# A change to a kernel

A Trainium2 kernel in raw Bass. Each change is traced through the code before it is run; then its result is given, and at the end why.

## The inputs

From the reference program:

~~~python
kernel_name = 'mk_dlrm_tower_d1_rec_r8_270b8a'
~~~

The reference program's inputs, by name, type and shape:

~~~text
dense_ctx: float32 [2048, 16]
ids: int32 [2048, 27]
tbl_0: float32 [12500, 128]
tbl_1: float32 [1250, 128]
tbl_2: float32 [1250, 128]
tbl_3: float32 [125000, 128]
tbl_4: float32 [1250, 128]
tbl_5: float32 [1000, 128]
tbl_6: float32 [12500, 128]
tbl_7: float32 [1250, 128]
tbl_8: float32 [1250, 128]
tbl_9: float32 [12500, 128]
tbl_10: float32 [1250, 128]
tbl_11: float32 [1000, 128]
tbl_12: float32 [12500, 128]
tbl_13: float32 [12500, 128]
tbl_14: float32 [1250, 128]
tbl_15: float32 [1000, 128]
tbl_16: float32 [12500, 128]
tbl_17: float32 [1000, 128]
tbl_18: float32 [1000, 128]
tbl_19: float32 [12500, 128]
tbl_20: float32 [1250, 128]
tbl_21: float32 [12500, 128]
tbl_22: float32 [1250, 128]
tbl_23: float32 [1250, 128]
tbl_24: float32 [1000, 128]
tbl_25: float32 [1000, 128]
tbl_26: float32 [1000, 128]
W_top1: float32 [367, 512]
b_top1: float32 [512]
W_top2: float32 [512, 256]
b_top2: float32 [256]
W_top3: float32 [256, 1]
~~~

## The kernel

This version passes the check below.

~~~python
import numpy as np
SAMPLES, DIM, FEATURES, DENSE = 2048, 128, 27, 16
TILE = 128
TILES = SAMPLES // TILE
UNIT_TILES = 2
UNIT = UNIT_TILES * TILE
UNITS = SAMPLES // UNIT
GROUPS, GROUP = 4, 32
HALF = GROUP // 2
PICKED_ROWS = {5: 1000, 11: 1000, 15: 1000, 17: 1000, 18: 1000, 24: 1000, 25: 1000, 26: 1000, 1: 1250, 2: 1250}
PICKED = list(PICKED_ROWS)
LAST_IN = range(1, UNITS)
GATHERED = [f for f in range(FEATURES) if f not in PICKED]
NP, NG = len(PICKED), len(GATHERED)
ORDER = GATHERED + PICKED[::-1]
CHUNKS = [-(-PICKED_ROWS[f] // 128) for f in PICKED]
FIRST = [sum(CHUNKS[:k]) for k in range(NP)]
ALL = sum(CHUNKS)
PICKS = [(u, k) for u in range(UNITS) for k in range(NP) if k < NP - 1 or u in LAST_IN]
BUNCHES = 2
BUNCH = max(CHUNKS) // BUNCHES
BUNCHES_IN_ALL = BUNCHES * len(PICKS)
FIRST_PICK = [sum(1 for v, _ in PICKS if v < u) for u in range(UNITS + 1)]
RING = 3
ID_SLOTS = 4
RAW = 4
SLOTS = 10
SKIPPED = 5
RUNS = 4
RUN = HALF * 2 // RUNS
SLOTS_BEFORE_LAST_RUN = 6
def bunches_in(n):
    u = n // UNIT_TILES + 1
    if u >= UNITS:
        return (0,) * SLOTS
    both = BUNCHES * (FIRST_PICK[u + 1] - FIRST_PICK[u])
    mine = both // 2 if n % UNIT_TILES else both - both // 2
    return tuple(int(slot != SKIPPED or mine == SLOTS) for slot in range(SLOTS))
SHIFTS = (FEATURES - 1) // 2
WRAPPED = FEATURES + SHIFTS
PARTS = 3
ANCHORS = FEATURES // PARTS
PAIRS = ANCHORS * SHIFTS
DENSE_IN = [11, 5, 0]
PART_ROWS = [PAIRS + d for d in DENSE_IN]
H1, H2 = 512, 256
H1C, H2C = H1 // 128, H2 // 128
MLP = H1C + H2C + 1
PER_BANK = 4
NB = -(-(NG + 1) // PER_BANK)
def gathered_in(n):
    return GATHERED if n // UNIT_TILES in LAST_IN else GATHERED + PICKED[-1:]
def bank_of(n, j):
    return j * PER_BANK, min(PER_BANK, len(gathered_in(n)) - j * PER_BANK)
def gathers_until(n, j):
    return sum(bank_of(m, j)[1] for m in range(n % 2, n + 1, 2))
TRIPS = [(2 * u, 2 * u + 2) for u in range(UNITS - 1)] + [(TILES - 2, TILES - 1), (TILES - 1, TILES)]
WHOLE = UNITS - 1
ROTATING = WHOLE - 1
ZT_TILES = 4
def results_in(n):
    u = n // 2 - 1
    if n % 2:
        return [(u, 2), (u, 3)] * (u >= 0) + [("pairs", n - 1)] + [(u, 4), (u, 5)] * (u >= 0)
    return [(u - 1, 6)] * (u >= 1) + [("pairs", n - 1)] * (n < TILES - 2) + [(u, 0), (u, 1)] * (n < TILES - 2)
RESULTS = [result for n in range(1, TILES - 1) for result in results_in(n)]
def first_layer_rows():
    rows = []
    dense = FEATURES * (FEATURES - 1) // 2
    for part in range(PARTS):
        for i in range(part * ANCHORS, (part + 1) * ANCHORS):
            for k in range(1, SHIFTS + 1):
                a, b = sorted((ORDER[i], ORDER[(i + k) % FEATURES]))
                rows.append(b * (b - 1) // 2 + a)
        rows += range(dense, dense + DENSE_IN[part])
        dense += DENSE_IN[part]
        rows += [-1] * (128 - PART_ROWS[part])
    return np.array(rows)
def row_numbers():
    return np.concatenate([n * np.arange(128)[:, None] + np.arange(n)[None, :] for n in CHUNKS], axis=1)
def build(nc, ids, picked_ids, tables, picked_tables, denseT, w1, b1, w2, b2, w3, ident_in, row_of_in, zeros_in, out):
    from contextlib import ExitStack
    import concourse.bass as bass
    from concourse import mybir
    from concourse.alu_op_type import AluOpType as ALU
    F32, F32R, I32, U32 = mybir.dt.float32, mybir.dt.float32r, mybir.dt.int32, mybir.dt.uint32
    ACT = mybir.ActivationFunctionType
    ctx = ExitStack()
    with ctx:
        def sb(name, shape, dt=F32):
            return ctx.enter_context(nc.sbuf_tensor(name, shape, dt))
        def pb(name, banks=1):
            return ctx.enter_context(nc.psum_tensor(name, [128, 512] if banks == 1 else [128, banks, 512], F32))
        def sem(name):
            return ctx.enter_context(nc.semaphore(name))
        ident = sb("ident", [128, 128])
        row_of = sb("row_of", [128, ALL])
        index = sb("index", [128, TILES, FEATURES], I32)
        ids_of = sb("ids_of", [128, ID_SLOTS, UNIT], I32)
        rows = sb("rows", [128, 2, NG + 1, DIM])
        hi = sb("hi", [128, ALL * DIM], F32R)
        lo = sb("lo", [128, ALL * DIM], F32R)
        onehot = sb("onehot", [128, RING, BUNCH, UNIT], F32R)
        pickedT = sb("pickedT", [128, 2, NP, UNIT])
        eT = sb("eT", [128, 2, TILE, FEATURES])
        pairs = sb("pairs", [128, WRAPPED, GROUP])
        packed = sb("packed", [128, FEATURES, SHIFTS])
        zT = sb("zT", [128, PARTS, ZT_TILES * TILE])
        w1s = sb("w1s", [128, PARTS, H1])
        w2s = sb("w2s", [128, H1C, H2])
        w3s = sb("w3s", [128, H2C])
        b1s = sb("b1s", [128, H1C])
        b2s = sb("b2s", [128, H2C])
        h1 = sb("h1", [128, H1C, UNIT])
        h2 = sb("h2", [128, H2C, UNIT])
        ys = sb("ys", [1, 2, UNIT])
        turned = pb("turned")
        dots = pb("dots", 2)
        pick = [pb(f"pick{k}") for k in range(2)]
        layer = [pb(f"layer{k}") for k in range(2)]
        numbers = pb("numbers")
        index_loaded = [sem("index_loaded_0"), sem("index_loaded_1"), sem("index_loaded_rest")]
        gathered = [[sem(f"gathered{k}_{j}") for j in range(NB)] for k in range(2)]
        ident_loaded, row_of_loaded, numbers_ready = sem("ident_loaded"), sem("row_of_loaded"), sem("numbers_ready")
        weights_loaded = sem("weights_loaded")
        table_loaded = [sem(f"table_loaded{k}") for k in range(NP)]
        ids_loaded = [sem(f"ids_loaded{k}") for k in range(ID_SLOTS)]
        hi_split, lo_split = sem("hi_split"), sem("lo_split")
        dots_cleared = sem("dots_cleared")
        turned_filled, turned_copied = sem("turned_filled"), sem("turned_copied")
        onehot_ready, onehot_used = sem("onehot_ready"), sem("onehot_used")
        pick_copied, picked_placed = sem("pick_copied"), sem("picked_placed")
        dots_filled, dots_regrouped = sem("dots_filled"), sem("dots_regrouped")
        pairs_packed = sem("pairs_packed")
        zturn_filled, zT_copied = sem("zturn_filled"), sem("zT_copied")
        dense_loaded = [sem(f"dense_loaded{k}") for k in range(2)]
        layer_filled, layer_copied = sem("layer_filled"), sem("layer_copied")
        y_stored = [sem(f"y_stored{k}") for k in range(2)]
        raw_halves = [pickedT[:, 1, :, :].rearrange("p f b -> p (f b)"), eT[:, 1, :, :].rearrange("p b f -> p (b f)")]
        def raw_of(k):
            half, at = raw_halves[k % RAW // 2], k % 2 * max(CHUNKS) * DIM
            return half[:, at:at + CHUNKS[k] * DIM]
        def chunks_of(k):
            return slice(FIRST[k] * DIM, (FIRST[k] + CHUNKS[k]) * DIM)
        def bunch(i):
            (u, k), part = PICKS[i // BUNCHES], i % BUNCHES
            n = CHUNKS[k] // BUNCHES
            return u, k, range(FIRST[k] + part * n, FIRST[k] + (part + 1) * n)
        def zT_columns(trip):
            t0, t1 = TRIPS[trip]
            return slice(t0 % ZT_TILES * TILE, (t0 % ZT_TILES + t1 - t0) * TILE)
        def turned_bank(n, j):
            return pick[1] if n >= TILES - 2 and (NB * (n - TILES + 2) + j) % 2 else turned
        def layer_place(trip, m):
            t0, t1 = TRIPS[trip]
            bank = (layer[RESULTS.index((trip, m)) % 2] if trip < ROTATING
                    else [layer[0], layer[1], pick[0]][(MLP * (trip - ROTATING) + m) % 3])
            return bank, (t1 - t0) * TILE
        def pairs_bank(n):
            return layer[RESULTS.index(("pairs", n)) % 2] if n < TILES - 3 else numbers
        all_tables = tables | {PICKED[-1]: picked_tables[-1].rearrange("p (c d) -> (p c) d", d=DIM)}
        block = ctx.enter_context(nc.Block())
        @block.gpsimd
        def _(pool):
            for n in range(TILES):
                if n < 3:
                    pool.wait_ge(index_loaded[n], 16)
                for a, f in enumerate(gathered_in(n)):
                    if n >= 2 and a % PER_BANK == 0:
                        pool.wait_ge(turned_filled, NB * (n - 2) + a // PER_BANK + 1)
                    pool.indirect_dma_start(
                        rows[:, n % 2, a, :], None, all_tables[f],
                        bass.IndirectOffsetOnAxis(ap=index[:, n, f:f + 1].bitcast(U32), axis=0),
                    ).then_inc(gathered[n % 2][a // PER_BANK], 16)
        @block.sync
        def _(sp):
            by_tile = ids.rearrange("(n p) f -> p n f", p=TILE)
            def load_ids(i):
                u, k = PICKS[i]
                if i >= ID_SLOTS:
                    sp.wait_ge(onehot_ready, BUNCHES * (i - ID_SLOTS + 1))
                sp.dma_start(ids_of[:, i % ID_SLOTS, :],
                             picked_ids[k:k + 1, u * UNIT:(u + 1) * UNIT].partition_broadcast(128)
                             .rearrange("p o b -> p (o b)")).then_inc(ids_loaded[i % ID_SLOTS], 16)
            def load_dense(u):
                if u >= 2:
                    sp.wait_ge(layer_filled, MLP * (u - 2) + H1C)
                at = 0
                for part, d in enumerate(DENSE_IN):
                    if d:
                        sp.dma_start(zT[PAIRS:PAIRS + d, part, u % 2 * UNIT:(u % 2 + 1) * UNIT],
                                     denseT[at:at + d, u * UNIT:(u + 1) * UNIT]).then_inc(dense_loaded[u % 2], 16)
                        at += d
            def store_y(trip):
                t0, t1 = TRIPS[trip]
                sp.wait_ge(layer_copied, MLP * (trip + 1))
                sp.dma_start(out[t0 * TILE:t1 * TILE, :].rearrange("b o -> o b"),
                             ys[:, trip % 2, 0:(t1 - t0) * TILE]).then_inc(y_stored[trip % 2], 16)
            sp.dma_start(index[:, 0, :], by_tile[:, 0, :]).then_inc(index_loaded[0], 16)
            load_ids(0)
            load_ids(1)
            sp.dma_start(index[:, 1, :], by_tile[:, 1, :]).then_inc(index_loaded[1], 16)
            for k in range(2, NP):
                if k < ID_SLOTS:
                    load_ids(k)
                elif k > ID_SLOTS:
                    load_ids(k - 1)
                if k >= RAW:
                    sp.wait_ge(lo_split, k - RAW + 1)
                sp.dma_start(raw_of(k), picked_tables[k]).then_inc(table_loaded[k], 16)
                if k == RAW - 1:
                    sp.dma_start(index[:, 2:TILES, :], by_tile[:, 2:TILES, :]).then_inc(index_loaded[2], 16)
            load_ids(NP - 1)
            sp.dma_start(w1s[:, :, :], w1.rearrange("(a r) n -> r a n", a=PARTS)).then_inc(weights_loaded, 16)
            sp.dma_start(w2s[:, :, :], w2.rearrange("(c p) n -> p c n", p=128)).then_inc(weights_loaded, 16)
            sp.dma_start(w3s[:, :], w3).then_inc(weights_loaded, 16)
            sp.dma_start(b1s[:, :], b1).then_inc(weights_loaded, 16)
            sp.dma_start(b2s[:, :], b2).then_inc(weights_loaded, 16)
            for part in range(1, PARTS):
                r = PART_ROWS[part]
                sp.dma_start(zT[r:128, part, :], zeros_in[0:128 - r, :]).then_inc(weights_loaded, 16)
            load_dense(0)
            load_dense(1)
            for i in range(NP, len(PICKS)):
                load_ids(i)
                u, k = PICKS[i]
                if k == NP // 2 and u >= 3:
                    store_y(u - 3)
                    load_dense(u - 1)
            load_dense(UNITS - 1)
            for trip in range(UNITS - 3, len(TRIPS)):
                store_y(trip)
            for k in range(2):
                sp.wait_ge(y_stored[k], 16 * len(range(k, len(TRIPS), 2)))
        @block.scalar
        def _(act):
            act.dma_start(row_of[:, :], row_of_in).then_inc(row_of_loaded, 16)
            act.dma_start(raw_of(0), picked_tables[0]).then_inc(table_loaded[0], 16)
            act.dma_start(raw_of(1), picked_tables[1]).then_inc(table_loaded[1], 16)
            act.dma_start(ident[:, :], ident_in).then_inc(ident_loaded, 16)
            def split_high(k):
                act.wait_ge(table_loaded[k], 16)
                nc.scalar.copy(hi[:, chunks_of(k)], raw_of(k)).then_inc(hi_split, 1)
            def copy_turned(n, j):
                if j == 0 and n >= 2:
                    act.wait_ge(dots_filled, RUNS * (n - 1))
                if j == 0 and n == 1:
                    act.wait_ge(lo_split, NP)
                act.wait_ge(turned_filled, NB * n + j + 1)
                a, fs = bank_of(n, j)
                nc.scalar.copy(eT[:, n % 2, :, a:a + fs],
                               turned_bank(n, j)[:, 0:fs * TILE].rearrange("p (f b) -> p b f", f=fs))\
                  .then_inc(turned_copied, 1)
            picks_seen = [0]
            def copy_picks(count):
                for i in range(picks_seen[0], picks_seen[0] + count):
                    u, k, _ = bunch(i)
                    if i % BUNCHES == BUNCHES - 1:
                        if u >= 2 and k == 0:
                            act.wait_ge(picked_placed, 2 * UNIT_TILES * (u - 1))
                        act.wait_ge(onehot_used, i + 1)
                        nc.scalar.copy(pickedT[:, u % 2, NP - 1 - k, :], pick[i // BUNCHES % 2][:, 0:UNIT])\
                          .then_inc(pick_copied, 1)
                picks_seen[0] += count
            def place_picked(n, part):
                u, t = n // UNIT_TILES, n % UNIT_TILES
                if n >= 2 and part == 0:
                    act.wait_ge(dots_filled, RUNS * (n - 1))
                if part == 0:
                    act.wait_ge(pick_copied, FIRST_PICK[u + 1])
                at, to = ((0 if u in LAST_IN else 1), NP // 2) if part == 0 else (NP // 2, NP)
                nc.scalar.copy(eT[:, n % 2, :, NG + at:NG + to],
                               pickedT[:, u % 2, at:to, t * TILE:(t + 1) * TILE].rearrange("p f b -> p b f"))\
                  .then_inc(picked_placed, 1)
            def pack(n):
                act.wait_ge(dots_regrouped, n + 1)
                if n >= 1:
                    act.wait_ge(zturn_filled, n)
                flat = pairs[:, :, :].rearrange("p j i -> p (j i)")
                by_anchor = bass.AP(flat.tensor, flat.offset + GROUP,
                                    [list(flat.ap[0]), [GROUP + 1, FEATURES], [GROUP, SHIFTS]])
                nc.scalar.copy(packed[:, :, :], by_anchor).then_inc(pairs_packed, 1)
            def copy_zT(n):
                act.wait_ge(zturn_filled, n + 1)
                if n >= ZT_TILES:
                    act.wait_ge(layer_filled, MLP * (n // 2 - 2) + H1C)
                at = n % ZT_TILES * TILE
                nc.scalar.copy(zT[0:PAIRS, :, at:at + TILE],
                               pairs_bank(n)[0:PAIRS, 0:PARTS * TILE].rearrange("p (a b) -> p a b", a=PARTS))\
                  .then_inc(zT_copied, 1)
            def copy_layer(trip, m):
                act.wait_ge(layer_filled, MLP * trip + m + 1)
                bank, n = layer_place(trip, m)
                if m < H1C:
                    op = nc.scalar.activation(h1[:, m, 0:n], bank[:, 0:n], ACT.Relu, bias=b1s[:, m:m + 1])
                elif m < H1C + H2C:
                    op = nc.scalar.activation(h2[:, m - H1C, 0:n], bank[:, 0:n], ACT.Relu,
                                              bias=b2s[:, m - H1C:m - H1C + 1])
                else:
                    if trip >= 2:
                        act.wait_ge(y_stored[trip % 2], 16 * (trip // 2))
                    op = nc.scalar.copy(ys[:, trip % 2, 0:n], bank[0:1, 0:n])
                op.then_inc(layer_copied, 1)
            act.wait_ge(row_of_loaded, 16)
            nc.scalar.copy(numbers[:, 0:ALL], row_of[:, :]).then_inc(numbers_ready, 1)
            split_high(0)
            split_high(1)
            for k in range(FIRST_PICK[1]):
                if k + 2 < NP:
                    split_high(k + 2)
                copy_picks(BUNCHES)
            act.wait_ge(weights_loaded, 16 * (PARTS + 4))
            for j in range(NB):
                copy_turned(0, j)
                copy_picks(bunches_in(0)[2 * j])
                copy_picks(bunches_in(0)[2 * j + 1])
                if j == 2:
                    place_picked(0, 0)
                elif j == 3:
                    place_picked(0, 1)
            for n in range(1, TILES - 2):
                u, b = n // 2 - 1, bunches_in(n)
                copy_turned(n, 0)
                copy_picks(b[0])
                copy_picks(b[1])
                copy_turned(n, 1)
                place_picked(n, 0)
                if u >= 0 and n % 2:
                    copy_layer(u, 2)
                    copy_layer(u, 3)
                elif u >= 1:
                    copy_layer(u - 1, 6)
                copy_picks(b[2])
                copy_picks(b[3])
                copy_turned(n, 2)
                place_picked(n, 1)
                copy_picks(b[4])
                copy_picks(b[5])
                copy_turned(n, 3)
                copy_picks(b[6])
                pack(n - 1)
                copy_picks(b[7])
                copy_picks(b[8])
                copy_zT(n - 1)
                copy_turned(n, 4)
                copy_picks(b[9])
                if u >= 0:
                    copy_layer(u, 4 if n % 2 else 0)
                    copy_layer(u, 5 if n % 2 else 1)
            n, u = TILES - 2, ROTATING
            copy_turned(n, 0)
            place_picked(n, 0)
            copy_turned(n, 1)
            place_picked(n, 1)
            copy_turned(n, 2)
            copy_layer(u - 1, 6)
            copy_turned(n, 3)
            copy_turned(n, 4)
            pack(n - 1)
            copy_zT(n - 1)
            copy_layer(u, 0)
            place_picked(n + 1, 0)
            copy_layer(u, 1)
            copy_turned(n + 1, 0)
            copy_layer(u, 2)
            pack(n)
            copy_layer(u, 3)
            copy_zT(n)
            copy_turned(n + 1, 1)
            copy_layer(u, 4)
            copy_layer(u, 5)
            place_picked(n + 1, 1)
            copy_turned(n + 1, 2)
            copy_layer(u, 6)
            copy_layer(WHOLE, 0)
            copy_turned(n + 1, 3)
            copy_turned(n + 1, 4)
            for m in range(1, 5):
                copy_layer(WHOLE, m)
            pack(n + 1)
            copy_layer(WHOLE, 5)
            copy_zT(n + 1)
            for m in range(6, MLP):
                copy_layer(WHOLE, m)
            for m in range(MLP):
                copy_layer(WHOLE + 1, m)
        @block.vector
        def _(dve):
            nc.vector.memset(dots[:, :, :], 0.0).then_inc(dots_cleared, 1)
            dve.wait_ge(numbers_ready, 1)
            def one_hots(i):
                u, k, chunks = bunch(i)
                n, at = len(chunks), i // BUNCHES
                if i % BUNCHES == 0:
                    dve.wait_ge(ids_loaded[at % ID_SLOTS], 16 * (at // ID_SLOTS + 1))
                if i >= RING:
                    dve.wait_ge(onehot_used, i - RING + 1)
                nc.vector.tensor_tensor(
                    onehot[:, i % RING, 0:n, :],
                    ids_of[:, at % ID_SLOTS, :].unsqueeze(1).to_broadcast([128, n, UNIT]),
                    numbers[:, chunks.start:chunks.stop].unsqueeze(2).to_broadcast([128, n, UNIT]),
                    ALU.is_equal).then_inc(onehot_ready, 1)
            def split_low(k):
                dve.wait_ge(hi_split, k + 1)
                part = chunks_of(k)
                nc.vector.tensor_tensor(lo[:, part], raw_of(k), hi[:, part].bitcast(F32),
                                        ALU.subtract).then_inc(lo_split, 1)
            def regroup(n):
                dve.wait_ge(dots_filled, RUNS * (n + 1))
                if n >= 1:
                    dve.wait_ge(pairs_packed, n)
                by_pair = dots[:, :, 0:HALF * FEATURES].rearrange("p h (q j) -> p j h q", q=HALF)
                nc.vector.transpose(pairs[:, 0:FEATURES, :].rearrange("p j (h q) -> p j h q", h=2), by_pair)
                nc.vector.transpose(pairs[:, FEATURES:WRAPPED, :].rearrange("p j (h q) -> p j h q", h=2),
                                    by_pair[:, 0:SHIFTS, :, :]).then_inc(dots_regrouped, 1)
            at = 0
            for k in range(NP):
                for part in range(BUNCHES if k < FIRST_PICK[1] else 0):
                    one_hots(at)
                    at += 1
                split_low(k)
            used = BUNCHES * FIRST_PICK[1]
            for n in range(TILES):
                used += sum(bunches_in(n))
                more = sum(bunches_in(n + 1)[0:SLOTS_BEFORE_LAST_RUN]) if n + 1 < TILES else 0
                while at < min(used + more + RING, BUNCHES_IN_ALL):
                    one_hots(at)
                    at += 1
                regroup(n)
        @block.tensor
        def _(pe):
            def turn_rows(n, j):
                pe.wait_ge(gathered[n % 2][j], 16 * gathers_until(n, j))
                if turned_bank(n, j) is pick[1]:
                    pe.wait_ge(pick_copied, len(PICKS))
                if n >= TILES - 2 and NB * n + j - 1 > NB * (TILES - 2):
                    pe.wait_ge(turned_copied, NB * n + j - 1)
                elif NB * n + j >= 1:
                    pe.wait_ge(turned_copied, min(NB * n + j, NB * (TILES - 2)))
                for c in range(bank_of(n, j)[1]):
                    op = nc.tensor.transpose(turned_bank(n, j)[:, c * TILE:(c + 1) * TILE],
                                             rows[:, n % 2, j * PER_BANK + c, :], ident[:, :])
                op.then_inc(turned_filled, 1)
            picks_done = [0]
            def picks(count):
                for i in range(picks_done[0], picks_done[0] + count):
                    u, k, chunks = bunch(i)
                    at = i // BUNCHES
                    bank = pick[at % 2]
                    if i % BUNCHES == 0 and at >= 2:
                        pe.wait_ge(pick_copied, at - 1)
                    if u <= 1 and i % BUNCHES == 0:
                        pe.wait_ge(lo_split, k + 1)
                    pe.wait_ge(onehot_ready, i + 1)
                    for c, chunk in enumerate(chunks):
                        part = slice(chunk * DIM, (chunk + 1) * DIM)
                        first = chunk == FIRST[k]
                        last = chunk == FIRST[k] + CHUNKS[k] - 1
                        nc.tensor.matmul(bank[:, 0:UNIT], hi[:, part], onehot[:, i % RING, c, :], start=first, stop=False)
                        op = nc.tensor.matmul(bank[:, 0:UNIT], lo[:, part], onehot[:, i % RING, c, :], start=False, stop=last)
                    op.then_inc(onehot_used, 1)
                picks_done[0] += count
            def dot_products(n, run):
                if run == 0:
                    pe.wait_ge(turned_copied, NB * (n + 1))
                    pe.wait_ge(picked_placed, 2 * (n + 1))
                    if n == 0:
                        pe.wait_ge(dots_cleared, 1)
                    else:
                        pe.wait_ge(dots_regrouped, n)
                h, first = run * RUN // HALF, run * RUN % HALF
                for q in range(first, first + RUN):
                    for g in range(GROUPS):
                        b = g * GROUP + h * HALF + q
                        op = nc.tensor.matmul(dots[g * 32:g * 32 + FEATURES, h, q * FEATURES:(q + 1) * FEATURES],
                                              eT[:, n % 2, b, :], eT[:, n % 2, b, :], start=True, stop=True,
                                              tile_position=(0, 32 * g))
                op.then_inc(dots_filled, 1)
            def wait_bank(result):
                e = RESULTS.index(result)
                if e >= 2:
                    kind, at = RESULTS[e - 2]
                    if kind == "pairs":
                        pe.wait_ge(zT_copied, at + 1)
                    else:
                        pe.wait_ge(layer_copied, MLP * kind + at + 1)
            def turn_pairs(n):
                pe.wait_ge(pairs_packed, n + 1)
                if n >= 1:
                    pe.wait_ge(zT_copied, n)
                if pairs_bank(n) is numbers:
                    pe.wait_ge(onehot_ready, BUNCHES_IN_ALL)
                else:
                    wait_bank(("pairs", n))
                for part in range(PARTS):
                    src = packed[:, part * ANCHORS:(part + 1) * ANCHORS, :].rearrange("p i k -> p (i k)")
                    op = nc.tensor.transpose(pairs_bank(n)[0:PAIRS, part * TILE:(part + 1) * TILE], src, ident[:, :])
                op.then_inc(zturn_filled, 1)
            def dense_layer(trip, m):
                t0, t1 = TRIPS[trip]
                if m == 0:
                    pe.wait_ge(zT_copied, t1)
                    pe.wait_ge(dense_loaded[min(trip, WHOLE) % 2], 32 * (min(trip, WHOLE) // 2 + 1))
                bank, n = layer_place(trip, m)
                result = MLP * trip + m
                if trip < ROTATING:
                    wait_bank((trip, m))
                else:
                    pe.wait_ge(layer_copied, max(result - 2, MLP * ROTATING))
                    if result == MLP * ROTATING:
                        pe.wait_ge(pick_copied, len(PICKS))
                cols = zT_columns(trip)
                if m < H1C:
                    terms = [(w1s[:, p, m * 128:(m + 1) * 128], zT[:, p, cols]) for p in range(PARTS)]
                elif m < H1C + H2C:
                    a = (m - H1C) * 128
                    terms = [(w2s[:, c, a:a + 128], h1[:, c, 0:n]) for c in range(H1C)]
                else:
                    terms = [(w3s[:, c:c + 1], h2[:, c, 0:n]) for c in range(H2C)]
                to = bank[0:128 if m < MLP - 1 else 1, 0:n]
                before = 0 if m < H1C + H2C else H1C
                for i, (w, x) in enumerate(terms):
                    if m >= H1C:
                        pe.wait_ge(layer_copied, MLP * trip + before + i + 1)
                    op = nc.tensor.matmul(to, w, x, start=i == 0, stop=i == len(terms) - 1)
                op.then_inc(layer_filled, 1)
            pe.wait_ge(ident_loaded, 16)
            for k in range(FIRST_PICK[1]):
                picks(BUNCHES)
            pe.wait_ge(weights_loaded, 16 * (PARTS + 4))
            for j in range(NB):
                turn_rows(0, j)
                picks(bunches_in(0)[2 * j])
                picks(bunches_in(0)[2 * j + 1])
            for n in range(1, TILES - 2):
                u, b = n // 2 - 1, bunches_in(n)
                dot_products(n - 1, 0)
                turn_rows(n, 0)
                picks(b[0])
                picks(b[1])
                dot_products(n - 1, 1)
                turn_rows(n, 1)
                if u >= 0 and n % 2:
                    dense_layer(u, 2)
                    dense_layer(u, 3)
                elif u >= 1:
                    dense_layer(u - 1, 6)
                picks(b[2])
                picks(b[3])
                dot_products(n - 1, 2)
                turn_rows(n, 2)
                picks(b[4])
                picks(b[5])
                dot_products(n - 1, 3)
                turn_rows(n, 3)
                picks(b[6])
                picks(b[7])
                picks(b[8])
                turn_pairs(n - 1)
                turn_rows(n, 4)
                picks(b[9])
                if u >= 0:
                    dense_layer(u, 4 if n % 2 else 0)
                    dense_layer(u, 5 if n % 2 else 1)
            n, u = TILES - 2, ROTATING
            dot_products(n - 1, 0)
            turn_rows(n, 0)
            dot_products(n - 1, 1)
            turn_rows(n, 1)
            dot_products(n - 1, 2)
            turn_rows(n, 2)
            dot_products(n - 1, 3)
            dense_layer(u - 1, 6)
            turn_rows(n, 3)
            turn_rows(n, 4)
            dot_products(n, 0)
            turn_pairs(n - 1)
            dot_products(n, 1)
            dense_layer(u, 0)
            dot_products(n, 2)
            dense_layer(u, 1)
            dot_products(n, 3)
            turn_rows(n + 1, 0)
            dense_layer(u, 2)
            dense_layer(u, 3)
            turn_pairs(n)
            turn_rows(n + 1, 1)
            dense_layer(u, 4)
            dense_layer(u, 5)
            turn_rows(n + 1, 2)
            dense_layer(u, 6)
            dense_layer(WHOLE, 0)
            turn_rows(n + 1, 3)
            turn_rows(n + 1, 4)
            dense_layer(WHOLE, 1)
            dot_products(n + 1, 0)
            dense_layer(WHOLE, 2)
            dot_products(n + 1, 1)
            dot_products(n + 1, 2)
            dense_layer(WHOLE, 3)
            dot_products(n + 1, 3)
            dense_layer(WHOLE, 4)
            dense_layer(WHOLE, 5)
            turn_pairs(n + 1)
            dense_layer(WHOLE, 6)
            for m in range(MLP):
                dense_layer(WHOLE + 1, m)
def kernel(**inputs):
    import concourse.bacc as bacc
    from concourse import mybir
    from concourse.bass_utils import run_bass_kernel_spmd
    nc = bacc.Bacc("TRN2", target_bir_lowering=False, num_devices=1)
    ids = np.ascontiguousarray(inputs["ids"])
    w1 = np.asarray(inputs["W_top1"])
    w1 = np.concatenate([w1, np.zeros((1, H1), w1.dtype)])
    arrays = {
        "ids": ids,
        "picked_ids": np.ascontiguousarray(ids.T[PICKED]),
        "denseT": np.ascontiguousarray(np.asarray(inputs["dense_ctx"]).T),
        "w1": np.ascontiguousarray(w1[first_layer_rows()]),
        "b1": np.ascontiguousarray(np.asarray(inputs["b_top1"]).reshape(H1C, 128).T),
        "w2": np.ascontiguousarray(inputs["W_top2"]),
        "b2": np.ascontiguousarray(np.asarray(inputs["b_top2"]).reshape(H2C, 128).T),
        "w3": np.ascontiguousarray(np.asarray(inputs["W_top3"]).reshape(H2C, 128).T),
        "ident_in": np.eye(128, dtype=np.float32),
        "row_of_in": row_numbers().astype(np.float32),
        "zeros_in": np.zeros((128 - PAIRS, ZT_TILES * TILE), np.float32),
    }
    for f in GATHERED:
        arrays[f"tbl_{f}"] = np.ascontiguousarray(inputs[f"tbl_{f}"])
    for f, n in zip(PICKED, CHUNKS):
        padded = np.zeros((128 * n, DIM), np.float32)
        padded[:PICKED_ROWS[f]] = np.asarray(inputs[f"tbl_{f}"])
        arrays[f"picked_{f}"] = padded.reshape(128, n * DIM)
    aps = {n: nc.dram_tensor(f"in_{n}", a.shape, mybir.dt.from_np(a.dtype), kind="ExternalInput").ap()
           for n, a in arrays.items()}
    tables = {f: aps.pop(f"tbl_{f}") for f in GATHERED}
    picked_tables = [aps.pop(f"picked_{f}") for f in PICKED]
    out = nc.dram_tensor("out_y", [SAMPLES, 1], mybir.dt.float32, kind="ExternalOutput").ap()
    build(nc, tables=tables, picked_tables=picked_tables, out=out, **aps)
    result = run_bass_kernel_spmd(nc, [{f"in_{n}": a for n, a in arrays.items()}], core_ids=[0])
    return result.results[0]["out_y"]
~~~

## The check

Each version is built for the chip and then run in the instruction-level simulator with its race detector on. The run must end, and the outputs must be finite and agree with the reference within bounds. A version can fail by a data race, a semaphore race, a deadlock, NaN or inf, wrong values, a read of memory that it has not written, or a refusal by the build. The simulator fills memory that was never written with NaN and refuses most reads of bytes that still belong to an earlier tile. The race detector takes semaphore waits and drains, with what follows from them, as order. Queue order serves between TensorE's matmuls and transposes, except in the row-tile case below; on another engine it does not order a compute instruction's write after an earlier compute instruction's read, whatever the distance. It also counts as data races, when nothing orders them, two engines on one PSUM bank and 32-partition quadrant, reads included; two matmuls from different row tiles of one tiling mode into one bank and quadrant; and two Pool instructions in which different Q7 cores both read or both write the same 16 partitions, the cores being counted from each operand's start partition. A wait on an engine's compute instruction covers its earlier compute instructions. Most reads of SBUF or PSUM bytes last written under another tensor's name are refused, padding included.

## Change 1, to the kernel above

~~~diff
--- before.py
+++ after.py
@@ -7,16 +7,19 @@
 UNITS = SAMPLES // UNIT
 GROUPS, GROUP = 4, 32
 HALF = GROUP // 2
-PICKED_ROWS = {5: 1000, 11: 1000, 15: 1000, 17: 1000, 18: 1000, 24: 1000, 25: 1000, 26: 1000, 1: 1250, 2: 1250}
+PICKED_ROWS = {5: 1000, 11: 1000, 15: 1000, 17: 1000, 18: 1000, 24: 1000, 25: 1000, 26: 1000, 1: 1250, 2: 1250, 4: 1250}
 PICKED = list(PICKED_ROWS)
-LAST_IN = range(1, UNITS)
+SOME_UNITS = {2: range(1, UNITS), 4: (6, 7)}
 GATHERED = [f for f in range(FEATURES) if f not in PICKED]
 NP, NG = len(PICKED), len(GATHERED)
 ORDER = GATHERED + PICKED[::-1]
 CHUNKS = [-(-PICKED_ROWS[f] // 128) for f in PICKED]
 FIRST = [sum(CHUNKS[:k]) for k in range(NP)]
 ALL = sum(CHUNKS)
-PICKS = [(u, k) for u in range(UNITS) for k in range(NP) if k < NP - 1 or u in LAST_IN]
+def picked_in(u):
+    return sum(1 for f in PICKED if u in SOME_UNITS.get(f, range(UNITS)))
+PICKS = [(u, k) for u in range(UNITS) for k in range(picked_in(u))]
+FIRST_HALF = 6
 BUNCHES = 2
 BUNCH = max(CHUNKS) // BUNCHES
 BUNCHES_IN_ALL = BUNCHES * len(PICKS)
@@ -24,18 +27,18 @@
 RING = 3
 ID_SLOTS = 4
 RAW = 4
-SLOTS = 10
-SKIPPED = 5
+SLOTS = 11
+SKIPPED = (6, 5)
 RUNS = 4
 RUN = HALF * 2 // RUNS
-SLOTS_BEFORE_LAST_RUN = 6
+SLOTS_BEFORE_LAST_RUN = 7
 def bunches_in(n):
     u = n // UNIT_TILES + 1
     if u >= UNITS:
         return (0,) * SLOTS
     both = BUNCHES * (FIRST_PICK[u + 1] - FIRST_PICK[u])
     mine = both // 2 if n % UNIT_TILES else both - both // 2
-    return tuple(int(slot != SKIPPED or mine == SLOTS) for slot in range(SLOTS))
+    return tuple(int(slot not in SKIPPED[:SLOTS - mine]) for slot in range(SLOTS))
 SHIFTS = (FEATURES - 1) // 2
 WRAPPED = FEATURES + SHIFTS
 PARTS = 3
@@ -47,11 +50,16 @@
 H1C, H2C = H1 // 128, H2 // 128
 MLP = H1C + H2C + 1
 PER_BANK = 4
-NB = -(-(NG + 1) // PER_BANK)
+ROWS = NG + NP - picked_in(0)
+NB = -(-ROWS // PER_BANK)
 def gathered_in(n):
-    return GATHERED if n // UNIT_TILES in LAST_IN else GATHERED + PICKED[-1:]
+    return ORDER[:NG + NP - picked_in(n // UNIT_TILES)]
 def bank_of(n, j):
-    return j * PER_BANK, min(PER_BANK, len(gathered_in(n)) - j * PER_BANK)
+    count = len(gathered_in(n))
+    ends = [min(b * PER_BANK, count - (NB - b)) for b in range(NB)] + [count]
+    return ends[j], ends[j + 1] - ends[j]
+def bank_with(n, a):
+    return max(j for j in range(NB) if bank_of(n, j)[0] <= a)
 def gathers_until(n, j):
     return sum(bank_of(m, j)[1] for m in range(n % 2, n + 1, 2))
 TRIPS = [(2 * u, 2 * u + 2) for u in range(UNITS - 1)] + [(TILES - 2, TILES - 1), (TILES - 1, TILES)]
@@ -97,11 +105,11 @@
         row_of = sb("row_of", [128, ALL])
         index = sb("index", [128, TILES, FEATURES], I32)
         ids_of = sb("ids_of", [128, ID_SLOTS, UNIT], I32)
-        rows = sb("rows", [128, 2, NG + 1, DIM])
+        rows = sb("rows", [128, 2, ROWS, DIM])
         hi = sb("hi", [128, ALL * DIM], F32R)
         lo = sb("lo", [128, ALL * DIM], F32R)
         onehot = sb("onehot", [128, RING, BUNCH, UNIT], F32R)
-        pickedT = sb("pickedT", [128, 2, NP, UNIT])
+        pickedT = sb("pickedT", [128, 3, FIRST_HALF, UNIT])
         eT = sb("eT", [128, 2, TILE, FEATURES])
         pairs = sb("pairs", [128, WRAPPED, GROUP])
         packed = sb("packed", [128, FEATURES, SHIFTS])
@@ -113,7 +121,7 @@
         b2s = sb("b2s", [128, H2C])
         h1 = sb("h1", [128, H1C, UNIT])
         h2 = sb("h2", [128, H2C, UNIT])
-        ys = sb("ys", [1, 2, UNIT])
+        ys = sb("ys", [128, 2, UNIT // GROUPS])
         turned = pb("turned")
         dots = pb("dots", 2)
         pick = [pb(f"pick{k}") for k in range(2)]
@@ -136,10 +144,11 @@
         dense_loaded = [sem(f"dense_loaded{k}") for k in range(2)]
         layer_filled, layer_copied = sem("layer_filled"), sem("layer_copied")
         y_stored = [sem(f"y_stored{k}") for k in range(2)]
-        raw_halves = [pickedT[:, 1, :, :].rearrange("p f b -> p (f b)"), eT[:, 1, :, :].rearrange("p b f -> p (b f)")]
+        eT_1, size = eT[:, 1, :, :].rearrange("p b f -> p (b f)"), max(CHUNKS) * DIM
+        raw = [eT_1[:, 0:size], eT_1[:, size:2 * size], pickedT[:, 2, :, :].rearrange("p f b -> p (f b)"),
+               zT[:, :, :].rearrange("p a b -> p (a b)")]
         def raw_of(k):
-            half, at = raw_halves[k % RAW // 2], k % 2 * max(CHUNKS) * DIM
-            return half[:, at:at + CHUNKS[k] * DIM]
+            return raw[k % RAW][:, 0:CHUNKS[k] * DIM]
         def chunks_of(k):
             return slice(FIRST[k] * DIM, (FIRST[k] + CHUNKS[k]) * DIM)
         def bunch(i):
@@ -158,7 +167,7 @@
             return bank, (t1 - t0) * TILE
         def pairs_bank(n):
             return layer[RESULTS.index(("pairs", n)) % 2] if n < TILES - 3 else numbers
-        all_tables = tables | {PICKED[-1]: picked_tables[-1].rearrange("p (c d) -> (p c) d", d=DIM)}
+        all_tables = tables | {f: picked_tables[PICKED.index(f)].rearrange("p (c d) -> (p c) d", d=DIM) for f in SOME_UNITS}
         block = ctx.enter_context(nc.Block())
         @block.gpsimd
         def _(pool):
@@ -166,12 +175,12 @@
                 if n < 3:
                     pool.wait_ge(index_loaded[n], 16)
                 for a, f in enumerate(gathered_in(n)):
-                    if n >= 2 and a % PER_BANK == 0:
-                        pool.wait_ge(turned_filled, NB * (n - 2) + a // PER_BANK + 1)
+                    if n >= 2 and any(a == bank_of(m, j)[0] for m in (n - 2, n) for j in range(NB)):
+                        pool.wait_ge(turned_filled, NB * (n - 2) + max(bank_with(n - 2, a), bank_with(n, a)) + 1)
                     pool.indirect_dma_start(
                         rows[:, n % 2, a, :], None, all_tables[f],
                         bass.IndirectOffsetOnAxis(ap=index[:, n, f:f + 1].bitcast(U32), axis=0),
-                    ).then_inc(gathered[n % 2][a // PER_BANK], 16)
+                    ).then_inc(gathered[n % 2][bank_with(n, a)], 16)
         @block.sync
         def _(sp):
             by_tile = ids.rearrange("(n p) f -> p n f", p=TILE)
@@ -194,8 +203,8 @@
             def store_y(trip):
                 t0, t1 = TRIPS[trip]
                 sp.wait_ge(layer_copied, MLP * (trip + 1))
-                sp.dma_start(out[t0 * TILE:t1 * TILE, :].rearrange("b o -> o b"),
-                             ys[:, trip % 2, 0:(t1 - t0) * TILE]).then_inc(y_stored[trip % 2], 16)
+                sp.dma_start(out[t0 * TILE:t1 * TILE, :].rearrange("(g b) o -> g (b o)", g=GROUPS),
+                             ys[0:128:GROUP, trip % 2, 0:(t1 - t0) * TILE // GROUPS]).then_inc(y_stored[trip % 2], 16)
             sp.dma_start(index[:, 0, :], by_tile[:, 0, :]).then_inc(index_loaded[0], 16)
             load_ids(0)
             load_ids(1)
@@ -216,6 +225,7 @@
             sp.dma_start(w3s[:, :], w3).then_inc(weights_loaded, 16)
             sp.dma_start(b1s[:, :], b1).then_inc(weights_loaded, 16)
             sp.dma_start(b2s[:, :], b2).then_inc(weights_loaded, 16)
+            sp.wait_ge(lo_split, max(k for k in range(NP) if k % RAW == RAW - 1) + 1)
             for part in range(1, PARTS):
                 r = PART_ROWS[part]
                 sp.dma_start(zT[r:128, part, :], zeros_in[0:128 - r, :]).then_inc(weights_loaded, 16)
@@ -256,21 +266,27 @@
                 for i in range(picks_seen[0], picks_seen[0] + count):
                     u, k, _ = bunch(i)
                     if i % BUNCHES == BUNCHES - 1:
+                        half = int(k >= FIRST_HALF)
+                        third, at = (2 * u + half) % 3, (NP if half else FIRST_HALF) - 1 - k
+                        if u == 1 and k == 0:
+                            act.wait_ge(lo_split, NP)
                         if u >= 2 and k == 0:
                             act.wait_ge(picked_placed, 2 * UNIT_TILES * (u - 1))
+                        if u >= 1 and k == FIRST_HALF:
+                            act.wait_ge(picked_placed, 2 * UNIT_TILES * u - 1)
                         act.wait_ge(onehot_used, i + 1)
-                        nc.scalar.copy(pickedT[:, u % 2, NP - 1 - k, :], pick[i // BUNCHES % 2][:, 0:UNIT])\
+                        nc.scalar.copy(pickedT[:, third, at, :], pick[i // BUNCHES % 2][:, 0:UNIT])\
                           .then_inc(pick_copied, 1)
                 picks_seen[0] += count
-            def place_picked(n, part):
+            def place_picked(n, half):
                 u, t = n // UNIT_TILES, n % UNIT_TILES
-                if n >= 2 and part == 0:
+                if n >= 2 and half == 0:
                     act.wait_ge(dots_filled, RUNS * (n - 1))
-                if part == 0:
-                    act.wait_ge(pick_copied, FIRST_PICK[u + 1])
-                at, to = ((0 if u in LAST_IN else 1), NP // 2) if part == 0 else (NP // 2, NP)
-                nc.scalar.copy(eT[:, n % 2, :, NG + at:NG + to],
-                               pickedT[:, u % 2, at:to, t * TILE:(t + 1) * TILE].rearrange("p f b -> p b f"))\
+                act.wait_ge(pick_copied, FIRST_PICK[u + 1] if half else FIRST_PICK[u] + FIRST_HALF)
+                at, to = (NP - picked_in(u), NP - FIRST_HALF) if half else (0, FIRST_HALF)
+                first = NG + at + (0 if half else NP - FIRST_HALF)
+                nc.scalar.copy(eT[:, n % 2, :, first:first + to - at],
+                               pickedT[:, (2 * u + half) % 3, at:to, t * TILE:(t + 1) * TILE].rearrange("p f b -> p b f"))\
                   .then_inc(picked_placed, 1)
             def pack(n):
                 act.wait_ge(dots_regrouped, n + 1)
@@ -299,7 +315,7 @@
                 else:
                     if trip >= 2:
                         act.wait_ge(y_stored[trip % 2], 16 * (trip // 2))
-                    op = nc.scalar.copy(ys[:, trip % 2, 0:n], bank[0:1, 0:n])
+                    op = nc.scalar.copy(ys[:, trip % 2, 0:n // GROUPS], bank[:, 0:n // GROUPS])
                 op.then_inc(layer_copied, 1)
             act.wait_ge(row_of_loaded, 16)
             nc.scalar.copy(numbers[:, 0:ALL], row_of[:, :]).then_inc(numbers_ready, 1)
@@ -318,6 +334,7 @@
                     place_picked(0, 0)
                 elif j == 3:
                     place_picked(0, 1)
+            copy_picks(bunches_in(0)[10])
             for n in range(1, TILES - 2):
                 u, b = n // 2 - 1, bunches_in(n)
                 copy_turned(n, 0)
@@ -336,14 +353,15 @@
                 place_picked(n, 1)
                 copy_picks(b[4])
                 copy_picks(b[5])
+                copy_picks(b[6])
                 copy_turned(n, 3)
-                copy_picks(b[6])
+                copy_picks(b[7])
                 pack(n - 1)
-                copy_picks(b[7])
                 copy_picks(b[8])
+                copy_picks(b[9])
                 copy_zT(n - 1)
                 copy_turned(n, 4)
-                copy_picks(b[9])
+                copy_picks(b[10])
                 if u >= 0:
                     copy_layer(u, 4 if n % 2 else 0)
                     copy_layer(u, 5 if n % 2 else 1)
@@ -373,9 +391,10 @@
             copy_turned(n + 1, 2)
             copy_layer(u, 6)
             copy_layer(WHOLE, 0)
+            copy_layer(WHOLE, 1)
             copy_turned(n + 1, 3)
             copy_turned(n + 1, 4)
-            for m in range(1, 5):
+            for m in range(2, 5):
                 copy_layer(WHOLE, m)
             pack(n + 1)
             copy_layer(WHOLE, 5)
@@ -439,7 +458,7 @@
                     pe.wait_ge(turned_copied, min(NB * n + j, NB * (TILES - 2)))
                 for c in range(bank_of(n, j)[1]):
                     op = nc.tensor.transpose(turned_bank(n, j)[:, c * TILE:(c + 1) * TILE],
-                                             rows[:, n % 2, j * PER_BANK + c, :], ident[:, :])
+                                             rows[:, n % 2, bank_of(n, j)[0] + c, :], ident[:, :])
                 op.then_inc(turned_filled, 1)
             picks_done = [0]
             def picks(count):
@@ -516,12 +535,19 @@
                     a = (m - H1C) * 128
                     terms = [(w2s[:, c, a:a + 128], h1[:, c, 0:n]) for c in range(H1C)]
                 else:
-                    terms = [(w3s[:, c:c + 1], h2[:, c, 0:n]) for c in range(H2C)]
-                to = bank[0:128 if m < MLP - 1 else 1, 0:n]
-                before = 0 if m < H1C + H2C else H1C
+                    each = n // GROUPS
+                    for c in range(H2C):
+                        pe.wait_ge(layer_copied, MLP * trip + H1C + c + 1)
+                        for g in range(GROUPS):
+                            op = nc.tensor.matmul(bank[g * GROUP:g * GROUP + 1, 0:each], w3s[:, c:c + 1],
+                                                  h2[:, c, g * each:(g + 1) * each], start=c == 0, stop=c == H2C - 1,
+                                                  tile_position=(0, g * GROUP))
+                    op.then_inc(layer_filled, 1)
+                    return
+                to = bank[:, 0:n]
                 for i, (w, x) in enumerate(terms):
                     if m >= H1C:
-                        pe.wait_ge(layer_copied, MLP * trip + before + i + 1)
+                        pe.wait_ge(layer_copied, MLP * trip + i + 1)
                     op = nc.tensor.matmul(to, w, x, start=i == 0, stop=i == len(terms) - 1)
                 op.then_inc(layer_filled, 1)
             pe.wait_ge(ident_loaded, 16)
@@ -532,6 +558,7 @@
                 turn_rows(0, j)
                 picks(bunches_in(0)[2 * j])
                 picks(bunches_in(0)[2 * j + 1])
+            picks(bunches_in(0)[10])
             for n in range(1, TILES - 2):
                 u, b = n // 2 - 1, bunches_in(n)
                 dot_products(n - 1, 0)
@@ -551,14 +578,15 @@
                 turn_rows(n, 2)
                 picks(b[4])
                 picks(b[5])
+                picks(b[6])
                 dot_products(n - 1, 3)
                 turn_rows(n, 3)
-                picks(b[6])
                 picks(b[7])
                 picks(b[8])
+                picks(b[9])
                 turn_pairs(n - 1)
                 turn_rows(n, 4)
-                picks(b[9])
+                picks(b[10])
                 if u >= 0:
                     dense_layer(u, 4 if n % 2 else 0)
                     dense_layer(u, 5 if n % 2 else 1)
@@ -590,15 +618,15 @@
             turn_rows(n + 1, 2)
             dense_layer(u, 6)
             dense_layer(WHOLE, 0)
+            dense_layer(WHOLE, 1)
             turn_rows(n + 1, 3)
             turn_rows(n + 1, 4)
-            dense_layer(WHOLE, 1)
             dot_products(n + 1, 0)
+            dot_products(n + 1, 1)
             dense_layer(WHOLE, 2)
-            dot_products(n + 1, 1)
             dot_products(n + 1, 2)
+            dot_products(n + 1, 3)
             dense_layer(WHOLE, 3)
-            dot_products(n + 1, 3)
             dense_layer(WHOLE, 4)
             dense_layer(WHOLE, 5)
             turn_pairs(n + 1)
~~~

### Trace

1. The hunks in order.
- Constants: feature 4 becomes picked, in units 6 and 7 only. `picked_in`, `FIRST_HALF`, 11 slots, `SKIPPED` and `SLOTS_BEFORE_LAST_RUN` = 7 follow.
- `ROWS`, `gathered_in`, `bank_of` and `bank_with` set the gather banks.
- `pickedT` becomes three thirds of 6. `ys` becomes [128, 2, 64].
- `raw` now lies in `eT`, `pickedT` third 2 and `zT`.
- `all_tables` gains table 4. The Pool waits are rewritten, and `store_y` steps partitions by 32.
- SP gains a `lo_split` wait before the zero fills.
- `copy_picks` and `place_picked` use thirds.
- The last layer uses four column tiles.
- Slots and tail calls move on ACT and PE.

2. Sizes. NP = 11, NG = 16, `ALL` = 64 + 30 = 94. `picked_in` is 9 for unit 0, 10 for units 1 to 5 and 11 for 6 and 7, so `FIRST_PICK` = 0,9,19,29,39,49,59,70,81 and there are 162 bunches. `ROWS` = 18 and `NB` = 5.

3. SBUF bytes per partition, added up:
- ident 512, row_of 376, index 1728, ids_of 4096, rows 18432: 25144.
- hi and lo 96256: 121400. onehot 15360: 136760. pickedT 18432: 155192. eT 27648: 182840.
- pairs 5120, packed 1404, zT 6144, w1s 6144, w2s 4096: 205748.
- w3s, b1s and b2s 32, h1 4096, h2 2048, ys 512: 212436.
The Trainium skill's SBUF page leaves about 208 KiB. The margin is about 400 bytes, and rounding the odd tensors up to 32 bytes costs 76. It fits narrowly. PSUM stays at 8 banks.

4. Gather banks. Count 18 gives 4,4,4,4,2; 17 gives 4,4,4,4,1; 16 gives starts 0,4,8,12,15, sizes 4,4,4,3,1. Does Pool at n = 12 overwrite a row still unread? Tile 10 has starts 0,4,8,12,16. At a = 15 the wait is 50 + max(3,4) + 1 = 55, past bank 3, which read row 15. At a = 12 it is 54. Each increment goes to `bank_with(n, a)`, which matches `gathers_until`. PE reads `bank_of(n, j)[0] + c`. At n = 2, a = 16 waits for 5. Closed.

5. Feature positions. `ORDER` is 16 gathered, then 4, 2, 1, 26 and so on. Pick k belongs at NG + 10 - k. Half 0 stores at 5 - k and places from NG + 5: NG + 10 - k. Half 1 stores at 10 - k and places at NG + at. In unit 0, at = 2, so positions 18 to 26 are placed and 0 to 17 are gathered, 4 and 2 among them. The padded layout p*n + c fits the "(p c) d" view.

6. Thirds. Unit v half 0 takes 2v % 3, last used by unit v-2 half 1. The wait at k = 0 is 4(v-1) placements, all tiles through 2v-3. Half 1 takes the third of unit v-1 half 0, and its wait is 4v-1: tile 2v-1 half 0 is placement 2(2v-1)+1 = 4v-1. Could ACT wait on its own later placement? The k = 6 copy is bunch 13. With 10 bunches per tile it is slot 3 of tile 2v-1; with 11 it is slot 2. Both follow `place_picked(n, 0)`. For v = 1 the value is 3, already issued.

7. Raw buffers. `eT_1` has 3456 columns for 2560. Third 2 and `zT` have 1536 each for 1280. A reload of k waits `lo_split` k-3, which follows `hi_split`. First non-raw write of third 2 is unit 1, k = 0, behind `lo_split` 11; ACT's own earlier reads are covered through `hi_split`. `eT` half 1 is guarded in `copy_turned(1, 0)`. `zT` serves k = 3 and 7: SP waits for 8 before zero and dense loads, while `copy_zT(0)` follows ACT's wait for 11. The prologue `split_high` runs to k + 2 = 10, so 11 is reached.

8. Is `lo` chunk set 10 ordered before PE at unit 6, where `u <= 1` gives no wait? `onehot_ready` there comes from a DVE instruction after `split_low(10)`, and a wait covers earlier instructions of its engine. DVE in turn waited for `hi_split` 11.

9. Startup progress. SP at k = 10 needs `onehot_ready` 12 and `lo_split` 7, both from tables already issued. The wait for 8 before the zero fills needs table 7 only, and PE's prologue does not need weights. No cycle.

10. Slots. Mine = 10 drops slot 6; mine = 11 drops none; 18 + 100 + 44 = 162. Before `regroup(n-1)` DVE emits the first 7 slots plus 3; PE runs those 7 before `dot_products(n-1, 3)`. Slots 7 to 9 on PE precede `turn_pairs`, while ACT packs after slot 7. A new pick at slot 9 needs the copy finished at slot 6, which ACT issues earlier. Slot 10 follows on both sides. At units 3 to 7, SP stops in `store_y` after loading k = 5, while the lookahead of at most 10 bunches needs k ≤ 4. `dense_layer(4, 6)` in tile 12 comes before its last dot run, so that ends too.

11. Last layer. For c = 0 the wait is 7*trip + 5, for c = 1 it is +6: exactly the h2 copies. The four outputs start at partitions 0, 32, 64, 96 with tile positions to match, one row tile, so each `start` clears only its own quadrant. ACT reads all 128 partitions, 64 or 32 columns. Are the others written? `RESULTS` gives (0, 6) index 9, `layer[1]`, which (0, 1) at index 3 filled over 128 partitions and 256 columns. Trips 6, 7, 8 end in `layer[0]`, `layer[1]`, `pick[0]`, all filled before. The Trainium skill's PSUM page says clearing bits leaves the data, so the extra rows are finite and never stored.

12. Output. The DMA reads partitions 0, 32, 64, 96; g*each + b matches out for each = 64 or 32. The partition step is in dim 0 of a DMA, and the one-row step rule concerns compute engines. `y_stored` guards reuse of `ys`.

13. Tail. `dense_layer(7, 1)` is result 50 and waits `layer_copied` 48, that is (6, 5), copied before. ACT copies (7, 1) before `copy_turned(15, 3)`, as PE issues them. `turn_rows(15, 3)` needs `turned_copied` 77, the copy of (15, 1). The later dots need 80 and 32 placements, none behind a later PE item. Result 51 needs 49, already issued.

14. Weighing. No fault is found. The riskiest new access is the reuse of `pickedT` thirds, closed by `2 * UNIT_TILES * (u - 1)` and `2 * UNIT_TILES * u - 1`; next are the about 400 bytes of SBUF margin and the strided store. The forecast is a pass.

Verdict before the run: it passes the check (chance of passing: 86 in 100).

### Result

The version passed the check. It also gave the right result on a Trainium2 chip.

## Why change 1 passed

A near version failed with a semaphore race:

~~~text
SemaphoreRace: PE (I-5469) waits for semaphore $107 gathered0_4 >= 112, which can be met by Pool (I-666) (incremented it to 112) and also by Pool (I-774) (incremented it to 128): on hardware the wait may pass after either.
~~~

From that version to this one:

~~~diff
--- before.py
+++ after.py
@@ -176,6 +176,6 @@
                     pool.wait_ge(index_loaded[n], 16)
                 for a, f in enumerate(gathered_in(n)):
-                    if n >= 2 and a in (bank_of(n - 2, j)[0] for j in range(NB)):
-                        pool.wait_ge(turned_filled, NB * (n - 2) + bank_with(n - 2, a) + 1)
+                    if n >= 2 and any(a == bank_of(m, j)[0] for m in (n - 2, n) for j in range(NB)):
+                        pool.wait_ge(turned_filled, NB * (n - 2) + max(bank_with(n - 2, a), bank_with(n, a)) + 1)
                     pool.indirect_dma_start(
                         rows[:, n % 2, a, :], None, all_tables[f],
~~~

The fragile place is the last gather bank when the gathered count changes. For tile 10 the count is 17 and the bank starts are 0, 4, 8, 12, 16. For tile 12 the count is 16 and they are 0, 4, 8, 12, 15. Row 15 therefore moves from bank 3 to bank 4, and its gather now increments `gathered[0][4]`.

On that semaphore the even tiles add 32, then 16 each for tiles 2 to 10, reaching 112. Tile 12 brings it to 128. These are exactly the near version's numbers.

There Pool waited only at the starts of tile n - 2. At a = 15 it did not wait, and its last wait, at a = 12, was `turned_filled` 54. That protects row 15's bytes, which bank 3 of tile 10 reads. It does not show that PE has passed its bank 4 wait for 112, or that the gathers this wait counts have finished, so tile 12's increment could help meet it. A chip run of that version: not run.

The present line also tests the starts of tile n and takes `max(bank_with(n - 2, a), bank_with(n, a))`. At a = 15 this gives 50 + 4 + 1 = 55, reached only after bank 4 of tile 10 has been waited for and turned.

The deciding rule is the one behind the message: an increment that a wait does not count must be ordered after the wait or after the increments that the wait counts. The Trainium skill's DMA page warns likewise about DMAs in flight sharing one semaphore.

The trace in hindsight. The forecast was right. Step 4 decided it and has the right numbers, 54 and 55, but it asked only about row 15's bytes, which 54 already protects. It did not ask whether tile 12's increment could meet tile 10's wait, so the reason for 55 is missing.

Step 10: "A new pick at slot 9 needs the copy finished at slot 6" holds for the second tile of an 11-pick unit. In a 10-bunch tile slot 6 is dropped and that copy finishes at slot 5, also issued earlier.

The pass settles the narrow SBUF margin for the build. The chip's correct result supports the strided `ys` store.

To carry over. When a change makes bank boundaries vary between tiles that share per-bank DMA semaphores, check each gather that moves to another bank both against the last reader of its row and against the earlier wait on the semaphore it now increments.
